# A change to a kernel

A Trainium2 kernel in raw Bass. Each change is traced through the code before it is run; then its result is given, and at the end why.

## The inputs

From the reference program:

~~~python
kernel_name = 'mk_xattn_ffn_d1_seqx_r4_12f050'
~~~

The reference program's inputs, by name, type and shape:

~~~text
x: float32 [8, 256, 512]
ctx_2048: float32 [8, 256, 512]
L0_xattn_time_decay: float32 [512]
L0_xattn_time_first: float32 [512]
L0_ffn_gate_kernel: float32 [512, 8]
L0_ffn_wi_0: float32 [8, 512, 512]
L0_ffn_wi_1: float32 [8, 512, 512]
L0_ffn_wo: float32 [8, 512, 512]
~~~

## The kernel

This version passes the check below. Parts that the changes do not touch are left out, as marked.

~~~python
from contextlib import ExitStack
import concourse.bass as bass
from concourse import mybir
P = 128
B, T, C = 8, 256, 512
NTOK = B * T
NT = NTOK // P
NC = C // P
GT = 4
NG = NT // GT
GW = GT * P
EX, M = 8, 512
# ... lines 13 to 15 left out
CT = 5
# ... lines 17 to 19 left out
JT = NT
OOB = NTOK
OV = max(n * min(JT - CT, JT) if 2 * n <= 4 else (2 * NTOK + n * (P - 1)) // P - CT * n
         for n in range(1, EX + 1) if n <= 2 or (2 * NTOK + n * (P - 1)) // P - CT * n > 0)
F32, F32R = mybir.dt.float32, mybir.dt.float32r
BF16, I32, U32 = mybir.dt.bfloat16, mybir.dt.int32, mybir.dt.uint32
ALU, ACT, AX = mybir.AluOpType, mybir.ActivationFunctionType, mybir.AxisListType
def build(nc, x, ctx, decay, first, gate, wi0, wi1, wo, out):
    weights = [w.rearrange("e (k p) m -> e p k m", p=P) for w in (wi0, wi1, wo)]
# ... lines 29 to 33 left out
    with ExitStack() as keep:
        def sb(name, shape, dt=F32, stack=keep):
            return stack.enter_context(nc.sbuf_tensor(name, shape, dt))
        def sem(name):
            return keep.enter_context(nc.semaphore(name))
        raw = sb("raw", [P, 3, NK, M])
# ... lines 40 to 47 stand in the diff
        acc = sb("acc", [P, CT, C])
        idx = sb("idx", [P, 2, CT], I32)
        tiles_over = sb("tiles_over", [P, 1], I32)
        over_expert = sb("over_expert", [P, OV], I32)
        over_column = sb("over_column", [P, OV], I32)
        over_iota = sb("over_iota", [P, OV])
# ... lines 54 to 65 stand in the diff
        decay_row = sa("decay_row", [P, NC, GW])
        f1 = sa("f1", [P, 2, GW])
        f2 = sa("f2", [P, 4, GW])
        vs = sa("vs", [P, 2, GW])
        g1 = sa("g1", [P, 2, GW])
# ... lines 71 to 73 left out
        Y = sa("Y", [P, NC, GW])
        XN = sa("XN", [P, GT, C])
        XNT = sa("XNT", [P, 2, NC, P])
# ... lines 77 to 82 left out
        ve2 = sa("ve2", [P, GT]); q0 = sa("q0", [P, GT]); qa = sa("qa", [P, GT]); qb = sa("qb", [P, GT])
# ... lines 84 to 86 left out
        gk = sa("gk", [P, NC, EX])
        iota8 = sa("iota8", [P, EX])
        tok = sa("tok", [P, NT], I32)
        lg = sa("lg", [P, GT, EX]); m8 = sa("m8", [P, GT, 8]); i8 = sa("i8", [P, GT, 8], U32)
        idxf = sa("idxf", [P, GT, 2]); dlt = sa("dlt", [P, GT]); e2 = sa("e2", [P, GT])
        e2p = sa("e2p", [P, GT]); p1 = sa("p1", [P, GT])
        oh = sa("oh", [P, GT, 2, EX]); ohr = sa("ohr", [P, GT, 2, EX])
        msk = sa("msk", [P, GT, EX], BF16)
# ... lines 95 to 102 stand in the diff
        def sbb(name, shape, dt=F32):
            return sb(name, shape, dt, phase_b)
# ... lines 105 to 114 left out
        def sc(name, shape, dt=F32):
            return sb(name, shape, dt, phase_c)
        o_idx = sc("o_idx", [P, 2], I32)
        o_x = sc("o_x", [P, C]); o_acc = sc("o_acc", [P, C]); o_xt = sc("o_xt", [P, NK, P])
# ... lines 119 to 126 stand in the diff
        blank_made = sem("blank_made"); table_blank = sem("table_blank")
        const_made = sem("const_made"); ident_made = sem("ident_made")
# ... lines 129 to 133 left out
        f2_made = sem("f2_made")
        vs_made = sem("vs_made")
# ... lines 136 to 145 left out
        x1_made = sem("x1_made")
# ... lines 147 to 149 left out
        ln2 = sem("ln2"); ln2_act = sem("ln2_act")
# ... lines 151 to 153 left out
        xnt_made = sem("xnt_made")
        gated = sem("gated")
        route = sem("route")
        mask_made = sem("mask_made"); delta_made = sem("delta_made"); e2_made = sem("e2_made")
        ranked = sem("ranked")
        ranks_read = sem("ranks_read")
        rows_made = sem("rows_made")
        rec_stored = sem("rec_stored")
        row_init = sem("row_init")
        totals_made = sem("totals_made")
# ... lines 164 to 178 left out
        fin_made = sem("fin_made")
        acc_loaded = [sem(f"acc_loaded{j}") for j in range(CT)]
        acc_stored = [sem(f"acc_stored{j}") for j in range(CT)]
        over_made = sem("over_made"); over_ready = sem("over_ready")
        o_w = sem("o_w"); o_copied = sem("o_copied"); o_xin = sem("o_xin"); o_ain = sem("o_ain")
        o_xturn = sem("o_xturn"); o_xtm = sem("o_xtm"); o_h01 = sem("o_h01"); o_sm = sem("o_sm")
        o_hm = sem("o_hm"); o_hturn = sem("o_hturn"); o_htm = sem("o_htm"); o_out = sem("o_out")
# ... lines 186 to 192 stand in the diff
        @block.sync
        def _(sp):
            for g in range(NG):
                sp.dma_start(X[:, g * GT:(g + 1) * GT, :], x_in[:, g * GT:(g + 1) * GT, :]).then_inc(x_loaded[g], 16)
                if g == 0:
                    sp.dma_start(td[:, :], decay).then_inc(small_loaded, 16)
                    sp.dma_start(tf[:, :], first).then_inc(small_loaded, 16)
                    sp.dma_start(gk[:, :, :], gate).then_inc(small_loaded, 16)
# ... lines 201 to 226 left out
            sp.wait_ge(rec_stored, 16 * 2 * GT * (NG + 1))
            sp.wait_ge(x1_stored, 16 * NT)
            sp.sem_inc(phase_a_done, 1)
            sp.dma_start(lists[:, 0:EX * JT, :].rearrange("p (e j) w -> p e (j w)", e=EX),
                         table.rearrange("(e p j) w -> p e (j w)", e=EX, p=P)).then_inc(lists_loaded, 16)
            sp.wait_ge(xh_made, FT)
            with sp.Fori(1, EX) as e:
                for m in range(3):
                    sp.wait_ge(wl_made, (e - 1) * 3 * NK + NK * (m + 1))
                    sp.dma_start(raw[:, m, :, :], weights[m][e]).then_inc(raw_loaded[m], 16)
            sp.wait_ge(over_ready, 1)
            over = sp.value_load(tiles_over[0:1, 0:1], min_val=0, max_val=OV)
            with sp.If(over > 0):
                with sp.Fori(0, OV) as k:
                    sp.wait_ge(o_fin, k + 1)
                    e = sp.value_load(over_expert[0:1, bass.ds(k, 1)], min_val=0, max_val=EX - 1)
                    for m in range(3):
                        sp.dma_start(raw[:, m, :, :], weights[m][e]).then_inc(o_w, 16)
        @block.gpsimd
        def _(pool):
            for s_, n in ((f2_made, 2), (vs_made, 2), (b_scanned, 2), (den_made, 2),
# ... lines 248 to 250 left out
                pool.sem_inc(s_, n)
            pool.memset(ident[:, :], 0.0).then_inc(ident_made, 1)
            pool.wait_ge(ident_made, 1)
            pool.affine_select(out=ident[:, :], in_=ident[:, :], compare_op=ALU.not_equal, fill=1.0, base=0,
                               pattern=[[-1, P]], channel_multiplier=1).then_inc(ident_made, 1)
            pool.memset(before[:, :], 1.0).then_inc(const_made, 1)
            pool.memset(ones[:, :], 1.0)
            pool.memset(blank[:, :, 0], OOB).then_inc(blank_made, 1)
# ... lines 259 to 266 stand in the diff
            pool.iota(tok[:, :], [[P, NT]], base=0, channel_multiplier=1)
            pool.iota(over_iota[:, :], [[1, OV]], base=0, channel_multiplier=0, allow_small_or_imprecise_dtypes=True)
            pool.memset(ones8[:, :], 1.0)
            pool.iota(iota8[:, :], [[1, EX]], base=0, channel_multiplier=0, allow_small_or_imprecise_dtypes=True)
            pool.wait_ge(const_made, 1)
# ... lines 272 to 278 stand in the diff
                                            rec[:, j, c, :], None, bounds_check=last_entry,
                                            oob_is_err=False).then_inc(rec_stored, 16)
            last_entry, last_token = pool.to_reg(EX * NTOK - 1), pool.to_reg(NTOK - 1)
            def first_steps(s, c):
# ... lines 283 to 285 left out
                pool.tensor_copy(Y[:, c, 0:GW:T], vs[:, c % 2, 0:GW:T]).then_inc(first_made, 1)
            def unit(s, c):
# ... lines 288 to 297 left out
                pool.tensor_tensor(fv, fv, sv, ALU.add).then_inc(den_made, 1)
            def group(s, stores, more):
                first_steps(s, 0)
                first_steps(s, 1)
                if stores:
                    pool.wait_ge(row_init, 2)
                    pool.wait_ge(rows_made, s)
                    apart(pool)
                    store_entries(range(0, 3))
# ... lines 307 to 330 stand in the diff
            def gather_x(p, i):
# ... lines 332 to 368 left out
                expert(p, 1, False)
            expert(EX // 2 - 1, 0, False)
            expert(EX // 2 - 1, 1, True)
            pool.wait_ge(over_ready, 1)
            over = pool.value_load(tiles_over[0:1, 0:1], min_val=0, max_val=OV)
            with pool.If(over > 0):
                with pool.Fori(0, OV) as k:
                    pool.wait_ge(o_fin, k + 1)
                    col = pool.value_load(over_column[0:1, bass.ds(k, 1)], min_val=0, max_val=EX * JT)
# ... lines 378 to 393 left out
        def _(act):
# ... lines 395 to 405 left out
            def exponentials(s, c):
                un = s * NC + c
                act.wait_ge(k_turned, un + 1)
                act.wait_ge(b_scanned, un + 1)
                act.activation(f1[:, c % 2, :], bank[c % 2][:, :], ACT.Exp, bias=ub1[:, c:c + 1])
                act.wait_ge(y_made, un + 1)
                act.activation(f2[:, c, :], bank[c % 2][:, :], ACT.Exp, bias=ub2[:, c:c + 1]).then_inc(f2_made, 1)
                act.wait_ge(v_turned, un + 1)
                act.wait_ge(first_made, un + 1)
                act.activation(vs[:, c % 2, :], bank[2 + c % 2][:, :], ACT.Copy).then_inc(vs_made, 1)
            def inverse(s, c):
                un = s * NC + c
                fv = f2[:, c, :].rearrange("p (b t) -> p b t", t=T)[:, :, 1:T]
                act.wait_ge(den_made, un + 3)
                act.activation(fv, fv, ACT.Ln).then_inc(ln_made, 1)
                act.wait_ge(ln_made, un + 1)
                act.activation(fv, fv, ACT.Exp, scale=-1.0).then_inc(rden_made, 1)
            def normalise(g):
                for j in range(GT):
                    t = g * GT + j
                    act.activation(K[:, j, :], X[:, t, :], ACT.Identity, bias=nm1[:, bass.ds(t, 1)],
                                   scale=rs1[:, bass.ds(t, 1)]).then_inc(k_ready, 1)
            def normalised(b):
                act.wait_ge(xn_free, b + 1)
                act.wait_ge(ln2, (b + 1) * (LN1_STEPS + 2))
                for j in range(GT):
                    act.activation(XN[:, j, :], X[:, b * GT + j, :], ACT.Identity, bias=nm2[:, j:j + 1],
                                   scale=rs2[:, j:j + 1]).then_inc(xn_made, 1)
            def turned_norm(b, tiles):
                for j in tiles:
                    t = b * GT + j
                    act.wait_ge(xn_turned, t + 1)
# ... lines 438 to 494 stand in the diff
                r, j, tt = i // CT, i % CT, p * 2 * CT + i
                act.wait_ge(xg_turned, tt + 3)
                act.activation(xth[r][:, :, j * P:(j + 1) * P], bank[6 + i % 2].rearrange("p (k n) -> p k n", n=P),
# ... lines 498 to 536 left out
                expert(p, 1, False)
            expert(EX // 2 - 1, 0, False)
            expert(EX // 2 - 1, 1, True)
            act.wait_ge(over_ready, 1)
            over = act.value_load(tiles_over[0:1, 0:1], min_val=0, max_val=OV)
            with act.If(over > 0):
                with act.Fori(0, OV) as k:
                    act.wait_ge(o_xturn, k + 1)
                    act.activation(o_xt[:, :, :], bank[6].rearrange("p (k n) -> p k n", n=P), ACT.Copy).then_inc(o_xtm, 1)
                    act.wait_ge(o_h01, k + 1)
                    act.activation(o_s[:, :], bank[0][:, :], ACT.Silu).then_inc(o_sm, 1)
                    act.wait_ge(o_hturn, k + 1)
                    act.activation(o_ht[:, :, :], bank[7].rearrange("p (k n) -> p k n", n=P), ACT.Copy).then_inc(o_htm, 1)
        @block.vector
        def _(dve):
            def inv_sqrt(v, start, a, b, c, r, sem_, base, n):
# ... lines 553 to 567 left out
            def ln1_sums(t0, t1, n):
                for t in range(t0, t1):
                    dve.wait_ge(ln1_stat, t + 1)
                    apart(dve)
                    ins = dve.bn_aggr(mv1[:, t, :], stat1[:, t, :])
                ins.then_inc(ln1_sum, 1)
                dve.wait_ge(ln1_sum, n + 1)
                dve.tensor_scalar(ve[:, t0:t1], mv1[:, t0:t1, 1], EPS, None, ALU.add).then_inc(ln1, 1)
            def ln1_finish(t0, t1, n):
                w = slice(t0, t1)
                dve.wait_ge(ln1_act, 2 * n + 2)
                dve.wait_ge(ln1, n * (LN1_STEPS + 2) + 1)
                inv_sqrt(ve[:, w], r0[:, w], na[:, w], nb[:, w], ncf[:, w], rs1[:, w], ln1,
                         n * (LN1_STEPS + 2) + 1, NT)
# ... lines 582 to 593 stand in the diff
            dve.sem_inc(rows_made, 1)
            for g in range(1, NG):
                ln1_stats(g)
            def finish_y(s, c):
                un = s * NC + c
                yv, nv, rv = (z.rearrange("p (b t) -> p b t", t=T)[:, :, 1:T]
                              for z in (Y[:, c, :], g2[:, c % 2, :], f2[:, c, :]))
                dve.wait_ge(num_made, un + 1)
                dve.wait_ge(rden_made, un + 1)
                if c == 0:
                    dve.wait_ge(y_turned, s * GT + 1)
                dve.tensor_tensor(yv, nv, rv, ALU.mult).then_inc(y_made, 1)
            def scans(s, c):
                un, q = s * NC + c, c % 2
                dve.wait_ge(f2_made, un + 3)
                dve.wait_ge(vs_made, un + 3)
                dve.tensor_tensor(g1[:, q, :], f1[:, q, :], vs[:, q, :], ALU.mult).then_inc(g1_made, 1)
                dve.wait_ge(den_made, un + 1)
                dve.tensor_tensor_scan(st_b[:, q, 1:GW], decay_row[:, c, 0:GW - 1], f1[:, q, 0:GW - 1], 0.0,
                                       ALU.mult, ALU.add).then_inc(b_scanned, 1)
                dve.wait_ge(g1_made, un + 1)
                dve.tensor_tensor_scan(st_a[:, q, 1:GW], decay_row[:, c, 0:GW - 1], g1[:, q, 0:GW - 1], 0.0,
                                       ALU.mult, ALU.add).then_inc(a_scanned, 1)
            def numerator(s, c):
                un, q = s * NC + c, c % 2
                gv, av = (z.rearrange("p (b t) -> p b t", t=T)[:, :, 1:T] for z in (g2[:, q, :], st_a[:, q, :]))
                dve.wait_ge(g2_made, un + 1)
                dve.wait_ge(a_scanned, un + 1)
# ... lines 622 to 685 stand in the diff
                            apart(dve)
                            dve.bn_stats(stat2[:, i, :], X[:, b * GT + i, :]).then_inc(stat2_made, 1)
            def ln2_sums(b):
                for j in range(GT):
                    dve.wait_ge(stat2_made, b * GT + j + 1)
                    apart(dve)
                    ins = dve.bn_aggr(mv2[:, j, :], stat2[:, j, :])
                ins.then_inc(mv2_made, 1)
                dve.wait_ge(mv2_made, b + 1)
                dve.tensor_scalar(ve2[:, :], mv2[:, :, 1], EPS, None, ALU.add).then_inc(ln2, 1)
            def ln2_finish(b):
                dve.wait_ge(ln2_act, b * 2 + 2)
                dve.wait_ge(ln2, b * (LN1_STEPS + 2) + 1)
# ... lines 699 to 731 stand in the diff
            numerator(0, 0)
# ... lines 733 to 752 stand in the diff
                dve.wait_ge(xh_made, tt + 1)
                dve.tensor_tensor(xtl[r][:, :, j * P:(j + 1) * P], bank[6 + i % 2].rearrange("p (k n) -> p k n", n=P),
                                  xth[r][:, :, j * P:(j + 1) * P].bitcast(F32), ALU.subtract).then_inc(xl_made, 1)
# ... lines 756 to 802 left out
            with dve.Fori(0, EX // 2 - 1) as p:
                expert(p, 0, False)
# ... lines 805 to 836 stand in the diff
                    dve.wait_ge(o_sm, k + 1)
                    dve.wait_ge(o_h01, k + 1)
                    dve.wait_ge(o_copied, k * 3 + 3)
                    dve.tensor_tensor(o_h[:, :], bank[2][:, :], o_s[:, :], ALU.mult).then_inc(o_hm, 1)
                    dve.wait_ge(o_out, k + 1)
                    dve.wait_ge(o_ain, k * 16 + 16)
                    dve.scalar_tensor_tensor(o_r[:, :], bank[4][:, :], o_idx.bitcast(F32)[:, 1:2], o_acc[:, :],
                                             ALU.mult, ALU.add).then_inc(o_fin, 1)
        @block.tensor
        def _(pe):
# ... lines 847 to 849 left out
            def turn_kv(s, c):
                un = s * NC + c
                ch = slice(c * P, (c + 1) * P)
                if c == 0:
                    pe.wait_ge(k_ready, s * GT + GT)
                pe.wait_ge(f2_made, un + 1)
                for j in range(GT):
                    ins = pe.transpose(bank[c % 2][:, j * P:(j + 1) * P], K[:, j, ch], ident[:, :])
                ins.then_inc(k_turned, 1)
                if c == 0:
                    pe.wait_ge(v_loaded, s * 16 + 16)
                pe.wait_ge(vs_made, un + 1)
# ... lines 862 to 876 stand in the diff
                t = b * GT + j
                pe.wait_ge(xn_made, t + 1)
                pe.wait_ge(xnt_made, t + 1)
                pe.wait_ge(x1_made, b * GT + GT + 4)
# ... lines 881 to 899 stand in the diff
                    turn_norm(b, 0)
                    turn_norm(b, 1)
                    router(b, 0)
# ... lines 903 to 926 stand in the diff
            def turn_x(p, i):
# ... lines 928 to 930 left out
                for c in range(NK):
                    ins = pe.transpose(bank[6 + i % 2][:, c * P:(c + 1) * P], xg[:, i % 2, c * P:(c + 1) * P],
                                       ident[:, :])
                ins.then_inc(xg_turned, 1)
            def split_product(dst, parts):
                terms = [t for lh_, ll_, rh_, rl_ in parts for t in ((lh_, rh_), (lh_, rl_), (ll_, rh_))]
                for i, (a, b_) in enumerate(terms):
                    ins = pe.matmul(dst, a, b_, start=(i == 0), stop=(i == len(terms) - 1))
# ... lines 939 to 977 left out
            with pe.Fori(0, EX // 2 - 1) as p:
                expert(p, 0, False)
                expert(p, 1, False)
            expert(EX // 2 - 1, 0, False)
            expert(EX // 2 - 1, 1, True)
            pe.wait_ge(fin_made, EX * CT + 2)
            pe.wait_ge(over_ready, 1)
            over = pe.value_load(tiles_over[0:1, 0:1], min_val=0, max_val=OV)
            with pe.If(over > 0):
                with pe.Fori(0, OV) as k:
                    pe.wait_ge(o_xin, k * 16 + 16)
                    for c in range(NK):
                        ins = pe.transpose(bank[6][:, c * P:(c + 1) * P], o_x[:, c * P:(c + 1) * P], ident[:, :])
                    ins.then_inc(o_xturn, 1)
                    pe.wait_ge(o_xtm, k + 1)
                    pe.wait_ge(o_w, k * 48 + 48)
                    for m in range(2):
                        for c in range(NK):
                            ins = pe.matmul(bank[2 * m][:, :], o_xt[:, c, :], raw[:, m, c, :],
# ... lines 997 to 999 left out
                    for c in range(NK):
                        ins = pe.transpose(bank[7][:, c * P:(c + 1) * P], o_h[:, c * P:(c + 1) * P], ident[:, :])
# ... lines 1002 to 1029 left out
~~~

## The check

Each version is built for the chip and then run in the instruction-level simulator with its race detector on. The run must end, and the outputs must be finite and agree with the reference within bounds. A version can fail by a data race, a semaphore race, a deadlock, NaN or inf, wrong values, a read of memory that it has not written, or a refusal by the build. The simulator fills memory that was never written with NaN and refuses most reads of bytes that still belong to an earlier tile.

## Change 1, to the kernel above

~~~diff
--- before.py
+++ after.py
@@ -40,8 +40,6 @@
         wh = [sb("wh0", [P, 3, NK, M], F32R), None]
         wl = [sb("wl0", [P, 3, NK, M], F32R), None]
         ident = sb("ident", [P, P])
-        before = sb("before", [P, P], BF16)
-        ones = sb("ones", [P, P], BF16)
         lists = sb("lists", [P, EX * JT + 1, 2], I32)
         totals = sb("totals", [P, EX])
         xg = sb("xg", [P, 2, C])
@@ -54,12 +52,14 @@
         ones8 = sb("ones8", [P, EX])
         cnt_b = sb("cnt_b", [P, EX], I32); cnt_t = sb("cnt_t", [P, EX], I32)
         cnt_f = sb("cnt_f", [P, EX]); extra = sb("extra", [P, EX]); extra_sum = sb("extra_sum", [P, EX])
-        past = sb("past", [P, OV, EX]); past_n = sb("past_n", [P, OV, EX])
+        past = sb("past", [P, OV, EX])
         past_experts = sb("past_experts", [P, OV]); past_tiles = sb("past_tiles", [P, OV])
         over_j = sb("over_j", [P, OV]); over_c = sb("over_c", [P, OV]); over_d = sb("over_d", [P, OV])
         phase_a = ExitStack()
         def sa(name, shape, dt=F32):
             return sb(name, shape, dt, phase_a)
+        before = sa("before", [P, P], BF16)
+        ones = sa("ones", [P, P], BF16)
         X = sa("X", [P, NT, C])
         K = sa("K", [P, GT, C])
         V = sa("V", [P, GT, C])
@@ -95,8 +95,8 @@
         cum = sa("cum", [P, GT + 1, EX], BF16)
         rk = sa("rk", [P, GT, 2]); rki = sa("rki", [P, GT, 2], I32); lo7 = sa("lo7", [P, GT, 2], I32)
         hi4 = sa("hi4", [P, GT, 2], I32); ebs = sa("ebs", [P, GT, 2], I32); lh = sa("lh", [P, GT, 2], I32)
-        row = sa("row", [P, GT, 2], I32)
-        rec = sa("rec", [P, GT, 2, 2], I32)
+        rows = [sa(f"rows{i}", [P, GT, 2], I32) for i in range(2)]
+        recs = [sa(f"recs{i}", [P, GT, 2, 2], I32) for i in range(2)]
         blank = sa("blank", [P, P, 2], I32)
         phase_a.close()
         phase_b = ExitStack()
@@ -119,8 +119,8 @@
         o_s = sc("o_s", [P, M]); o_h = sc("o_h", [P, M]); o_ht = sc("o_ht", [P, NK, P]); o_r = sc("o_r", [P, C])
         phase_c.close()
         bank = [keep.enter_context(nc.psum_tensor(f"bank{i}", [P, 512], F32)) for i in range(8)]
-        logits = bank[6][:, 0:GT * EX].rearrange("p (j e) -> p j e", e=EX)
-        ranks = bank[6][:, 64:64 + GT * EX].rearrange("p (j e) -> p j e", e=EX)
+        logits, ranks = ([bank[i][:, at:at + GT * EX].rearrange("p (j e) -> p j e", e=EX) for i in (6, 7)]
+                         for at in (0, 64))
         x_loaded = [sem(f"x_loaded{g}") for g in range(NG)]
         small_loaded = sem("small_loaded")
         v_loaded = sem("v_loaded")
@@ -186,7 +186,7 @@
         o_fin = sem("o_fin"); o_sto = sem("o_sto")
         waits_ended = sem("waits_ended")
         LN1_STEPS = 4
-        ROUTE_STEPS = 21
+        ROUTE_STEPS, ROUTE_STEPS_HALF = 21, 19
         def apart(engine):
             engine.sem_inc(waits_ended, 1)
         block = keep.enter_context(nc.Block())
@@ -259,8 +259,8 @@
             pool.memset(blank[:, :, 1], 0).then_inc(blank_made, 1)
             pool.memset(lists[:, EX * JT, 0:1], OOB)
             pool.memset(lists[:, EX * JT, 1:2], 0)
-            pool.memset(row[:, :, :], EX * NTOK).then_inc(row_init, 1)
-            pool.memset(rec[:, :, :, :], 0).then_inc(row_init, 1)
+            pool.memset(rows[0][:, :, :], EX * NTOK).then_inc(row_init, 1)
+            pool.memset(recs[0][:, :, :, :], 0).then_inc(row_init, 1)
             pool.memset(cum[:, 0, :], 0.0)
             pool.memset(xg[:, :, :], 0.0).then_inc(b_cleared, 1)
             pool.memset(acc[:, :, :], 0.0).then_inc(b_cleared, 1)
@@ -272,7 +272,8 @@
             pool.affine_select(out=before[:, :], in_=before[:, :], compare_op=ALU.is_gt, fill=0.0, base=0,
                                pattern=[[1, P]], channel_multiplier=-1).then_inc(const_made, 1)
             pool.wait_ge(table_blank, 16)
-            def store_entries(n):
+            def store_entries(n, last=0):
+                row, rec = rows[last], recs[last]
                 for i in n:
                     j, c = i // 2, i % 2
                     pool.indirect_dma_start(table, bass.IndirectOffsetOnAxis(ap=row[:, j, c:c + 1], axis=0),
@@ -307,24 +308,29 @@
                 unit(s, 2)
                 first_steps(s, 2)
                 if stores:
-                    store_entries(range(3, 6))
+                    store_entries(range(3, 4))
                 unit(s, 3)
                 first_steps(s, 3)
                 if stores:
-                    store_entries(range(6, 2 * GT))
+                    store_entries(range(4, 6))
                 if more:
                     unit(s + 1, 0)
+                if stores:
+                    store_entries(range(6, 8))
+                if more:
                     unit(s + 1, 1)
+                if stores:
+                    store_entries(range(8, 2 * GT))
             unit(0, 0)
             unit(0, 1)
             group(0, False, True)
             with pool.Fori(1, NG - 1) as s:
                 group(s, True, True)
             group(NG - 1, True, False)
-            for g in (NG - 2, NG - 1):
-                pool.wait_ge(rows_made, g + 2)
+            for k, n, last in ((NG, range(2 * GT), 0), (NG + 1, range(GT), 1), (NG + 2, range(GT, 2 * GT), 1)):
+                pool.wait_ge(rows_made, k)
                 apart(pool)
-                store_entries(range(2 * GT))
+                store_entries(n, last)
             pool.wait_ge(b_cleared, 2)
             pool.wait_ge(lists_loaded, 16)
             lists_e = lists[:, 0:EX * JT, :].rearrange("p (e j) w -> p e j w", e=EX)
@@ -438,57 +444,62 @@
                     act.wait_ge(gated, t + 1)
                     act.activation(XNT[:, j % 2, :, :], bank[4 + j % 2].rearrange("p (k n) -> p k n", n=P),
                                    ACT.Copy).then_inc(xnt_made, 1)
-            def group(s, front, back, more):
+            def ln2_start(b):
+                act.wait_ge(ln2, b * (LN1_STEPS + 2) + 1)
+                act.activation(lnv2[:, :], ve2[:, :], ACT.Ln).then_inc(ln2_act, 1)
+                act.wait_ge(ln2_act, b * 2 + 1)
+                act.activation(q0[:, :], lnv2[:, :], ACT.Exp, scale=-0.5).then_inc(ln2_act, 1)
+            def weights(k, w=slice(0, GT)):
+                act.wait_ge(delta_made, k + 1)
+                act.activation(e2[:, w], dlt[:, w], ACT.Exp).then_inc(e2_made, 1)
+            def group(s, back, more):
                 b = s - 1
-                if front:
-                    inverse(s, 0)
-                    inverse(s, 1)
-                    exponentials(s, 2)
+                inverse(s, 0)
+                inverse(s, 1)
+                exponentials(s, 2)
                 if not back:
                     act.wait_ge(ln1, 2 * (LN1_STEPS + 2))
                 if more:
                     act.wait_ge(k_turned, (s + 1) * NC)
                     normalise(s + 1)
                 if back:
-                    act.wait_ge(ln2, b * (LN1_STEPS + 2) + 1)
-                    act.activation(lnv2[:, :], ve2[:, :], ACT.Ln).then_inc(ln2_act, 1)
-                    act.wait_ge(ln2_act, b * 2 + 1)
-                    act.activation(q0[:, :], lnv2[:, :], ACT.Exp, scale=-0.5).then_inc(ln2_act, 1)
-                if front:
-                    exponentials(s, 3)
-                if front:
-                    inverse(s, 2)
+                    ln2_start(b)
+                exponentials(s, 3)
                 if back:
                     normalised(b)
+                inverse(s, 2)
                 if more:
                     exponentials(s + 1, 0)
                 if back:
                     turned_norm(b, (0, 1))
-                if front:
-                    inverse(s, 3)
+                inverse(s, 3)
                 if more:
                     exponentials(s + 1, 1)
                 if back:
                     turned_norm(b, (2, 3))
-                if back:
-                    act.wait_ge(delta_made, b + 1)
-                    act.activation(e2[:, :], dlt[:, :], ACT.Exp).then_inc(e2_made, 1)
+                if not more:
+                    ln2_start(s)
+                    normalised(s)
+                if back:
+                    weights(b)
             first_inv_sqrt(r0[:, 0:GT], lnv[:, 0:GT], ve[:, 0:GT], 0)
             act.wait_ge(ln1, LN1_STEPS + 2)
             normalise(0)
             exponentials(0, 0)
             exponentials(0, 1)
             first_inv_sqrt(r0[:, GT:NT], lnv[:, GT:NT], ve[:, GT:NT], 1)
-            group(0, True, False, True)
+            group(0, False, True)
             with act.Fori(1, NG - 1) as s:
-                group(s, True, True, True)
-            group(NG - 1, True, True, False)
-            group(NG, False, True, False)
+                group(s, True, True)
+            group(NG - 1, True, False)
+            turned_norm(NG - 1, range(GT))
+            weights(NG - 1, slice(0, GT // 2))
+            weights(NG, slice(GT // 2, GT))
             for n in range(3 * NK):
                 if n % NK == 0:
                     act.wait_ge(raw_loaded[n // NK], 16)
                 act.activation(wh[0][:, n // NK, n % NK, :], raw[:, n // NK, n % NK, :], ACT.Copy).then_inc(wh_made, 1)
-            act.wait_ge(e2_made, NG)
+            act.wait_ge(e2_made, NG + 1)
             act.sem_inc(phase_a_done, 1)
             act.wait_ge(phase_a_done, 4)
             def x_high(p, i):
@@ -582,12 +593,12 @@
                 dve.scalar_tensor_tensor(nm1[:, w], mv1[:, w, 0], -1.0, rs1[:, w], ALU.mult, ALU.mult).then_inc(ln1, 1)
             ln1_stats(0)
             ln1_sums(0, GT, 0)
+            ln1_finish(0, GT, 0)
             dve.wait_ge(decay_exp, 2)
             dve.wait_ge(dve_prologue, 1)
             for c in range(NC):
                 last = dve.tensor_scalar(decay_row[:, c, :], decay_row[:, c, :], dd[:, c:c + 1], None, ALU.mult)
             last.then_inc(dve_prologue, 1)
-            ln1_finish(0, GT, 0)
             dve.wait_ge(dve_prologue, 2)
             dve.memset(decay_row[:, :, T:T + 1], 0.0).then_inc(dve_prologue, 1)
             dve.wait_ge(dve_prologue, 3)
@@ -622,64 +633,72 @@
                 dve.tensor_tensor(gv, gv, av, ALU.add).then_inc(num_made, 1)
             def w_low(h, l, r):
                 return dve.tensor_tensor(l, r, h.bitcast(F32), ALU.subtract)
-            def routing(s):
+            def routing(g, tiles=range(GT), k=None, last=0):
                 n = [0]
+                if k is None:
+                    k, base = g, g * ROUTE_STEPS
+                else:
+                    base = (NG - 1) * ROUTE_STEPS + (k - (NG - 1)) * ROUTE_STEPS_HALF
+                row, rec = rows[last], recs[last]
+                w, nt = slice(tiles.start, tiles.stop), len(tiles)
                 def step(ins):
                     n[0] += 1
                     ins.then_inc(route, 1)
-                    dve.wait_ge(route, s * ROUTE_STEPS + n[0])
-                dve.wait_ge(gated, s * GT + GT + 2)
-                dve.wait_ge(rec_stored, (s + 1) * 16 * 2 * GT)
-                step(dve.tensor_copy(lg[:, :, :], logits))
+                    dve.wait_ge(route, base + n[0])
+                dve.wait_ge(gated, g * GT + tiles.stop + 2)
+                if not last:
+                    dve.wait_ge(rec_stored, (g + 1) * 16 * 2 * GT)
+                step(dve.tensor_copy(lg[:, w, :], logits[last][:, w, :]))
                 apart(dve)
-                for j in range(GT):
+                for j in tiles:
                     ins = dve.max(m8[:, j, :], lg[:, j, :])
                 step(ins)
                 apart(dve)
-                for j in range(GT):
+                for j in tiles:
                     ins = dve.max_index(i8[:, j, :], m8[:, j, :], lg[:, j, :])
                 step(ins)
-                dve.tensor_tensor(dlt[:, :], m8[:, :, 1], m8[:, :, 0], ALU.subtract).then_inc(delta_made, 1)
-                step(dve.tensor_copy(idxf[:, :, :], i8[:, :, 0:2]))
-                step(dve.tensor_tensor(oh[:, :, :, :],
-                                       iota8[:, None, None, :].to_broadcast([P, GT, 2, EX]),
-                                       idxf[:, :, :, None].to_broadcast([P, GT, 2, EX]), ALU.is_equal))
-                step(dve.tensor_tensor(msk[:, :, :], oh[:, :, 0, :], oh[:, :, 1, :], ALU.add))
-                for j in range(GT):
+                dve.tensor_tensor(dlt[:, w], m8[:, w, 1], m8[:, w, 0], ALU.subtract).then_inc(delta_made, 1)
+                step(dve.tensor_copy(idxf[:, w, :], i8[:, w, 0:2]))
+                step(dve.tensor_tensor(oh[:, w, :, :],
+                                       iota8[:, None, None, :].to_broadcast([P, nt, 2, EX]),
+                                       idxf[:, w, :, None].to_broadcast([P, nt, 2, EX]), ALU.is_equal))
+                step(dve.tensor_tensor(msk[:, w, :], oh[:, w, 0, :], oh[:, w, 1, :], ALU.add))
+                for j in tiles:
                     ins = dve.tensor_tensor(cum[:, j + 1, :], cum[:, j, :], msk[:, j, :], ALU.add)
-                    if j < GT - 1:
+                    if j < tiles.stop - 1:
                         step(ins)
                 ins.then_inc(mask_made, 1)
-                step(dve.tensor_scalar(ebs[:, :, :], i8[:, :, 0:2].bitcast(I32), NTOK.bit_length() - 1, None,
+                step(dve.tensor_scalar(ebs[:, w, :], i8[:, w, 0:2].bitcast(I32), NTOK.bit_length() - 1, None,
                                        ALU.logical_shift_left))
-                dve.wait_ge(e2_made, s + 1)
-                step(dve.tensor_scalar(e2p[:, :], e2[:, :], 1.0, None, ALU.add))
-                step(dve.reciprocal(p1[:, :], e2p[:, :]))
+                dve.wait_ge(e2_made, k + 1)
+                step(dve.tensor_scalar(e2p[:, w], e2[:, w], 1.0, None, ALU.add))
+                step(dve.reciprocal(p1[:, w], e2p[:, w]))
                 recf = rec.bitcast(F32)
-                step(dve.tensor_copy(recf[:, :, 0, 1], p1[:, :]))
-                step(dve.tensor_tensor(recf[:, :, 1, 1], p1[:, :], e2[:, :], ALU.mult))
+                step(dve.tensor_copy(recf[:, w, 0, 1], p1[:, w]))
+                step(dve.tensor_tensor(recf[:, w, 1, 1], p1[:, w], e2[:, w], ALU.mult))
                 for q in range(2):
-                    ins = dve.tensor_copy(rec[:, :, q, 0], tok[:, bass.ds(s * GT, GT)])
+                    ins = dve.tensor_copy(rec[:, w, q, 0], tok[:, bass.ds(g * GT + tiles.start, nt)])
                 step(ins)
-                dve.wait_ge(ranked, s + 1)
-                step(dve.tensor_tensor(ohr[:, :, :, :], oh[:, :, :, :],
-                                       ranks[:, :, None, :].to_broadcast([P, GT, 2, EX]), ALU.mult))
-                dve.tensor_copy(cum[:, 0, :], cum[:, GT, :]).then_inc(ranks_read, 1)
-                step(dve.tensor_reduce(rk[:, :, :], ohr[:, :, :, :], AX.X, ALU.add))
-                step(dve.tensor_copy(rki[:, :, :], rk[:, :, :]))
-                step(dve.tensor_scalar(lo7[:, :, :], rki[:, :, :], P - 1, JT.bit_length() - 1,
+                dve.wait_ge(ranked, k + 1)
+                step(dve.tensor_tensor(ohr[:, w, :, :], oh[:, w, :, :],
+                                       ranks[last][:, w, None, :].to_broadcast([P, nt, 2, EX]), ALU.mult))
+                if tiles.stop == GT:
+                    dve.tensor_copy(cum[:, 0, :], cum[:, GT, :]).then_inc(ranks_read, 1)
+                step(dve.tensor_reduce(rk[:, w, :], ohr[:, w, :, :], AX.X, ALU.add))
+                step(dve.tensor_copy(rki[:, w, :], rk[:, w, :]))
+                step(dve.tensor_scalar(lo7[:, w, :], rki[:, w, :], P - 1, JT.bit_length() - 1,
                                        ALU.bitwise_and, ALU.logical_shift_left))
-                step(dve.tensor_scalar(hi4[:, :, :], rki[:, :, :], P.bit_length() - 1, None,
+                step(dve.tensor_scalar(hi4[:, w, :], rki[:, w, :], P.bit_length() - 1, None,
                                        ALU.logical_shift_right))
-                step(dve.tensor_tensor(lh[:, :, :], lo7[:, :, :], hi4[:, :, :], ALU.bitwise_or))
-                dve.tensor_tensor(row[:, :, :], lh[:, :, :], ebs[:, :, :], ALU.bitwise_or).then_inc(rows_made, 1)
-                assert n[0] == ROUTE_STEPS, n[0]
+                step(dve.tensor_tensor(lh[:, w, :], lo7[:, w, :], hi4[:, w, :], ALU.bitwise_or))
+                dve.tensor_tensor(row[:, w, :], lh[:, w, :], ebs[:, w, :], ALU.bitwise_or).then_inc(rows_made, 1)
+                assert n[0] == (ROUTE_STEPS if nt == GT else ROUTE_STEPS_HALF), n[0]
             dve.wait_ge(const_made, 2)
-            def residual(b, tiles):
+            def residual(b, tiles, first_bank=4):
                 for j in tiles:
                     t = b * GT + j
                     dve.wait_ge(y_turned, t + 2)
-                    dve.tensor_tensor(X[:, t, :], X[:, t, :], bank[4 + j][:, :], ALU.add).then_inc(x1_made, 1)
+                    dve.tensor_tensor(X[:, t, :], X[:, t, :], bank[first_bank + j][:, :], ALU.add).then_inc(x1_made, 1)
                     if j % 2:
                         for i in (j - 1, j):
                             dve.wait_ge(x1_made, b * GT + i + 5)
@@ -699,33 +718,33 @@
                 inv_sqrt(ve2[:, :], q0[:, :], qa[:, :], qb[:, :], qc[:, :], rs2[:, :], ln2,
                          b * (LN1_STEPS + 2) + 1, GT)
                 dve.scalar_tensor_tensor(nm2[:, :], mv2[:, :, 0], -1.0, rs2[:, :], ALU.mult, ALU.mult).then_inc(ln2, 1)
-            def group(s, front, back, more):
+            def group(s, back, more):
                 b = s - 1
                 if back:
                     residual(b, (0, 1))
-                if front:
-                    finish_y(s, 0)
-                    numerator(s, 1)
+                finish_y(s, 0)
+                numerator(s, 1)
                 if back:
                     residual(b, (2, 3))
                     ln2_sums(b)
-                if front:
-                    scans(s, 2)
-                    finish_y(s, 1)
-                    numerator(s, 2)
+                finish_y(s, 1)
                 if back:
                     ln2_finish(b)
-                if front:
-                    scans(s, 3)
-                    finish_y(s, 2)
-                    numerator(s, 3)
+                scans(s, 2)
+                numerator(s, 2)
+                scans(s, 3)
+                finish_y(s, 2)
+                numerator(s, 3)
                 if more:
                     scans(s + 1, 0)
-                if front:
-                    finish_y(s, 3)
+                finish_y(s, 3)
                 if more:
                     numerator(s + 1, 0)
                     scans(s + 1, 1)
+                else:
+                    residual(s, range(GT), 0)
+                    ln2_sums(s)
+                    ln2_finish(s)
                 if back:
                     routing(b)
             scans(0, 0)
@@ -733,20 +752,47 @@
             scans(0, 1)
             ln1_sums(GT, NT, 1)
             ln1_finish(GT, NT, 1)
-            group(0, True, False, True)
+            group(0, False, True)
             with dve.Fori(1, NG - 1) as s:
-                group(s, True, True, True)
-            group(NG - 1, True, True, False)
-            group(NG, False, True, False)
-            dve.wait_ge(rows_made, NG + 1)
+                group(s, True, True)
+            group(NG - 1, True, False)
+            routing(NG - 1, range(0, GT // 2), NG - 1, 1)
+            routing(NG - 1, range(GT // 2, GT), NG, 1)
+            dve.wait_ge(rows_made, NG + 2)
             dve.wait_ge(totals_made, 1)
-            dve.tensor_copy(totals[:, :], bank[6][:, 128:128 + EX]).then_inc(over_made, 1)
+            dve.tensor_copy(totals[:, :], bank[7][:, 128:128 + EX]).then_inc(over_made, 1)
             dve.wait_ge(over_made, 1)
             dve.sem_inc(phase_a_done, 1)
             for n in range(3 * NK):
                 m, k = n // NK, n % NK
                 dve.wait_ge(wh_made, n + 1)
                 w_low(wh[0][:, m, k, :], wl[0][:, m, k, :], raw[:, m, k, :]).then_inc(wl_made, 1)
+            n = [1]
+            def step(ins):
+                n[0] += 1
+                ins.then_inc(over_made, 1)
+                dve.wait_ge(over_made, n[0])
+            step(dve.tensor_scalar(cnt_f[:, :], totals[:, :], float(P - 1), None, ALU.add))
+            step(dve.tensor_copy(cnt_b[:, :], cnt_f[:, :]))
+            step(dve.tensor_scalar(cnt_t[:, :], cnt_b[:, :], P.bit_length() - 1, None, ALU.logical_shift_right))
+            step(dve.tensor_copy(cnt_f[:, :], cnt_t[:, :]))
+            step(dve.tensor_scalar(extra[:, :], cnt_f[:, :], -float(CT), 0.0, ALU.add, ALU.max))
+            step(dve.tensor_tensor_scan(extra_sum[:, :], ones8[:, :], extra[:, :], 0.0, ALU.mult, ALU.add))
+            step(dve.tensor_copy(tiles_over[:, :], extra_sum[:, EX - 1:EX]))
+            step(dve.tensor_tensor(past[:, :, :], over_iota[:, :, None].to_broadcast([P, OV, EX]),
+                                   extra_sum[:, None, :].to_broadcast([P, OV, EX]), ALU.is_ge))
+            step(dve.tensor_reduce(past_experts[:, :], past[:, :, :], AX.X, ALU.add))
+            step(dve.tensor_tensor(past[:, :, :], past[:, :, :],
+                                   extra[:, None, :].to_broadcast([P, OV, EX]), ALU.mult))
+            step(dve.tensor_reduce(past_tiles[:, :], past[:, :, :], AX.X, ALU.add))
+            step(dve.tensor_tensor(over_j[:, :], over_iota[:, :], past_tiles[:, :], ALU.subtract))
+            step(dve.scalar_tensor_tensor(over_c[:, :], past_experts[:, :], float(JT), over_j[:, :],
+                                          ALU.mult, ALU.add))
+            step(dve.tensor_scalar(over_d[:, :], over_c[:, :], float(CT), float(EX * JT), ALU.add, ALU.min))
+            step(dve.tensor_copy(over_column[:, :], over_d[:, :]))
+            step(dve.tensor_scalar(over_j[:, :], past_experts[:, :], float(EX - 1), None, ALU.min))
+            step(dve.tensor_copy(over_expert[:, :], over_j[:, :]))
+            dve.sem_inc(over_ready, 1)
             dve.wait_ge(phase_a_done, 4)
             def x_low(p, i):
                 r, j, tt = i // CT, i % CT, p * 2 * CT + i
@@ -805,32 +851,6 @@
                 expert(p, 1, False)
             expert(EX // 2 - 1, 0, False)
             expert(EX // 2 - 1, 1, True)
-            n = [1]
-            def step(ins):
-                n[0] += 1
-                ins.then_inc(over_made, 1)
-                dve.wait_ge(over_made, n[0])
-            step(dve.tensor_scalar(cnt_f[:, :], totals[:, :], float(P - 1), None, ALU.add))
-            step(dve.tensor_copy(cnt_b[:, :], cnt_f[:, :]))
-            step(dve.tensor_scalar(cnt_t[:, :], cnt_b[:, :], P.bit_length() - 1, None, ALU.logical_shift_right))
-            step(dve.tensor_copy(cnt_f[:, :], cnt_t[:, :]))
-            step(dve.tensor_scalar(extra[:, :], cnt_f[:, :], -float(CT), 0.0, ALU.add, ALU.max))
-            step(dve.tensor_tensor_scan(extra_sum[:, :], ones8[:, :], extra[:, :], 0.0, ALU.mult, ALU.add))
-            step(dve.tensor_copy(tiles_over[:, :], extra_sum[:, EX - 1:EX]))
-            step(dve.tensor_tensor(past[:, :, :], over_iota[:, :, None].to_broadcast([P, OV, EX]),
-                                   extra_sum[:, None, :].to_broadcast([P, OV, EX]), ALU.is_ge))
-            step(dve.tensor_tensor(past_n[:, :, :], past[:, :, :],
-                                   extra[:, None, :].to_broadcast([P, OV, EX]), ALU.mult))
-            step(dve.tensor_reduce(past_experts[:, :], past[:, :, :], AX.X, ALU.add))
-            step(dve.tensor_reduce(past_tiles[:, :], past_n[:, :, :], AX.X, ALU.add))
-            step(dve.tensor_tensor(over_j[:, :], over_iota[:, :], past_tiles[:, :], ALU.subtract))
-            step(dve.scalar_tensor_tensor(over_c[:, :], past_experts[:, :], float(JT), over_j[:, :],
-                                          ALU.mult, ALU.add))
-            step(dve.tensor_scalar(over_d[:, :], over_c[:, :], float(CT), float(EX * JT), ALU.add, ALU.min))
-            step(dve.tensor_copy(over_column[:, :], over_d[:, :]))
-            step(dve.tensor_scalar(over_j[:, :], past_experts[:, :], float(EX - 1), None, ALU.min))
-            step(dve.tensor_copy(over_expert[:, :], over_j[:, :]))
-            dve.sem_inc(over_ready, 1)
             over = dve.value_load(tiles_over[0:1, 0:1], min_val=0, max_val=OV)
             with dve.If(over > 0):
                 with dve.Fori(0, OV) as k:
@@ -862,15 +882,19 @@
                 for j in range(GT):
                     ins = pe.transpose(bank[2 + c % 2][:, j * P:(j + 1) * P], V[:, j, ch], ident[:, :])
                 ins.then_inc(v_turned, 1)
-            def turn_y(b):
+            def turn_y(b, first_bank=4):
                 pe.wait_ge(y_made, b * NC + NC + 4)
                 pe.wait_ge(first_made, b * NC + NC + 2)
-                pe.wait_ge(xnt_made, b * GT + 2)
-                pe.wait_ge(ranks_read, b + 1)
+                if first_bank == 4:
+                    pe.wait_ge(xnt_made, b * GT + 2)
+                    pe.wait_ge(ranks_read, b + 1)
+                    pe.wait_ge(x1_made, b * GT + GT)
+                else:
+                    pe.wait_ge(f2_made, NG * NC + 2)
+                    pe.wait_ge(vs_made, NG * NC + 2)
                 for j in range(GT):
-                    pe.wait_ge(x1_made, b * GT + j + 1)
                     for c in range(NC):
-                        ins = pe.transpose(bank[4 + j][:, c * P:(c + 1) * P], Y[:, c, j * P:(j + 1) * P],
+                        ins = pe.transpose(bank[first_bank + j][:, c * P:(c + 1) * P], Y[:, c, j * P:(j + 1) * P],
                                            ident[:, :])
                     ins.then_inc(y_turned, 1)
             def turn_norm(b, j):
@@ -881,19 +905,24 @@
                 for c in range(NC):
                     ins = pe.transpose(bank[4 + j % 2][:, c * P:(c + 1) * P], XN[:, j, c * P:(c + 1) * P], ident[:, :])
                 ins.then_inc(xn_turned, 1)
-            def router(b, j):
+            def router(b, j, last=0):
                 pe.wait_ge(xnt_made, b * GT + j + 3)
+                if j == 0 and not last:
+                    pe.wait_ge(ranks_read, b + 1)
                 for c in range(NC):
-                    ins = pe.matmul(logits[:, j, :], XNT[:, j % 2, c, :], gk[:, c, :],
+                    ins = pe.matmul(logits[last][:, j, :], XNT[:, j % 2, c, :], gk[:, c, :],
                                     start=(c == 0), stop=(c == NC - 1))
                 ins.then_inc(gated, 1)
-            def group(s, front, back, more):
+            def rank(k, w=slice(0, GT), last=0):
+                pe.wait_ge(mask_made, k + 1)
+                pe.matmul(ranks[last][:, w, :], before[:, :], msk[:, w, :], start=True, stop=False)
+                pe.matmul(ranks[last][:, w, :], ones[:, :], cum[:, w, :], start=False, stop=True).then_inc(ranked, 1)
+            def group(s, back, more):
                 b = s - 1
                 if back:
                     turn_y(b)
-                if front:
-                    turn_kv(s, 2)
-                    turn_kv(s, 3)
+                turn_kv(s, 2)
+                turn_kv(s, 3)
                 if more:
                     turn_kv(s + 1, 0)
                 if back:
@@ -903,24 +932,30 @@
                     router(b, 1)
                 if more:
                     turn_kv(s + 1, 1)
+                if not more:
+                    turn_y(s, 0)
                 if back:
                     turn_norm(b, 2)
                     turn_norm(b, 3)
                     router(b, 2)
                     router(b, 3)
                 if back:
-                    pe.wait_ge(mask_made, b + 1)
-                    pe.matmul(ranks, before[:, :], msk[:, :, :], start=True, stop=False)
-                    pe.matmul(ranks, ones[:, :], cum[:, 0:GT, :], start=False, stop=True).then_inc(ranked, 1)
+                    rank(b)
             turn_kv(0, 0)
             turn_kv(0, 1)
-            group(0, True, False, True)
+            group(0, False, True)
             with pe.Fori(1, NG - 1) as s:
-                group(s, True, True, True)
-            group(NG - 1, True, True, False)
-            group(NG, False, True, False)
+                group(s, True, True)
+            group(NG - 1, True, False)
+            turn_norm(NG - 1, 0)
+            for j in range(GT):
+                if j + 1 < GT:
+                    turn_norm(NG - 1, j + 1)
+                router(NG - 1, j, 1)
+            rank(NG - 1, slice(0, GT // 2), 1)
+            rank(NG, slice(GT // 2, GT), 1)
             pe.wait_ge(ranks_read, NG + 1)
-            pe.matmul(bank[6][:, 128:128 + EX], ones[:, :], cum[:, 0, :], start=True, stop=True).then_inc(totals_made, 1)
+            pe.matmul(bank[7][:, 128:128 + EX], ones[:, :], cum[:, 0, :], start=True, stop=True).then_inc(totals_made, 1)
             pe.wait_ge(totals_made, 1)
             pe.sem_inc(phase_a_done, 1)
             pe.wait_ge(over_made, 1)
~~~

### Trace

1. The diff, hunk by hunk.
 - `before`, `ones` move into `phase_a`; `past_n` goes.
 - `row`/`rec` become `rows[0..1]`, `recs[0..1]`.
 - `logits` and `ranks` become pairs in banks 6 and 7.
 - `ROUTE_STEPS_HALF = 19` is new.
 - Pool: `store_entries` takes `last`, stores are spread later, and the tail becomes three rounds.
 - ACT: `ln2_start`, `weights`; the last group also does LN2 of its own tiles.
 - DVE: `ln1_finish` moves earlier; `routing` takes a tile range; `residual` takes a first bank; `ln2_finish` moves before `scans(s, 2)`; the overflow arithmetic moves before `phase_a_done`.
 - PE: `turn_y(s, 0)` uses banks 0-3; the last router and ranks use bank 7; totals move to bank 7.

2. Moved buffers. Do `before` and `ones` outlive phase A? The last reader of `ones` is the totals matmul, that of `before` an earlier PE matmul in the last `rank`, and PE does `wait_ge(totals_made, 1)` before `sem_inc(phase_a_done, 1)`. Closed. Space: two more small tiles (96 bytes per partition), while `past_n` is removed, so there is no growth worth summing.

3. Store counts, with NG = 4, GT = 4. `rows_made` starts at 1 by `dve.sem_inc`. Routing 0, 1, 2 bring it to 4, the two halves to 6. Pool groups 1, 2, 3 wait 1, 2, 3; the tail waits 4, 5, 6; DVE waits `NG + 2` = 6. Stores per group: 0-2, 3, 4-5, 6-7, and `range(8, 8)` is empty. Total 24 + 8 + 4 + 4 = 40, times 16 = 640, equal to sync's `16 * 2 * GT * (NG + 1)`. Does a half read unwritten rows? `range(GT)` gives j = 0, 1 and `range(GT, 2 * GT)` gives j = 2, 3, each written by its half. `rows[1]` needs no initial fill.

4. Route counts. Full: three for top-k, three more to `msk`, three waited `cum`, six through the token copy, six after `ranked`: 21. A half has one waited `cum`: 19. Bases are 63 for k = 3 and 63 + 19 = 82 for k = 4. `ranks_read` is incremented once per full routing and once for the second half: with the start value implied by `NG + 1` it meets PE's wait. `e2_made` reaches 3 + 2 = 5 = `NG + 1`.

5. Can the reordered last group deadlock? DVE `ln2_finish(2)` needs ACT's `ln2_start(2)`, which follows `exponentials(3, 2)` and needs no `scans(3, 2)`. PE `turn_y(3, 0)` needs `finish_y(3, 3)`, which needs `inverse(3, 3)`; ACT reaches that after `turned_norm(2, (0, 1))`, whose transposes PE issued before. DVE `residual(3, ...)` needs only `turn_y(3, 0)`. ACT `ln2_start(3)` follows `turned_norm(2, (2, 3))`, fed by PE after `turn_y(3, 0)`. Routing(2) follows on DVE. No cycle. The increments of `xn_free` are left out.

6. Are banks 0-3 free for `turn_y(3, 0)`? It waits `f2_made` and `vs_made` at 18, which with start value 2 means all 16 ACT reads are done. Are `rs2`, `nm2` overwritten while `normalised(2)` reads them? `ln2_finish(3)` waits `ln2_act` 8, from ACT instructions issued after `normalised(2)`; ACT is a strict FIFO by the Trainium skill page on TensorE. Closed.

7. The overflow block. `over_iota` and `ones8` are written on Pool before the second `const_made`, beside `iota8`; DVE waits `const_made` 2. In `past`, the reduction to `past_experts` now precedes the in-place product, and each `step` waits. `over_made` counts on from 1. The arithmetic itself is closed.

8. Bank 7 in the tail. PE runs `turn_norm(3,0)`, `turn_norm(3,1)`, `router(3,0,1)`, `turn_norm(3,2)`, `router(3,1,1)`, `turn_norm(3,3)`, `router(3,2,1)`, `router(3,3,1)`, all four routers writing `logits[1]` in bank 7. Earlier bank 7 use by `residual(2)` is closed by `x1_made` 20 in `turn_norm`.
 The first half of the last routing waits `dve.wait_ge(gated, g * GT + tiles.stop + 2)` = 12 + 2 + 2 = 16. With start value 2 that is 14 routers, so tiles 12 and 13 only. It then runs `dve.tensor_copy(lg[:, w, :], logits[last][:, w, :])`, a DVE read of bank 7, columns 0-15.

9. Is `router(3, 2, 1)` held until that read ends? Its wait is `pe.wait_ge(xnt_made, b * GT + j + 3)` = 17, met by ACT's copy of tile 14. That copy waits `xn_turned` and `gated` 15, both from PE. The `ranks_read` wait is skipped, since j is 2 and `last` is 1. `turn_norm(3, 3)` waits `xn_made`, `xnt_made` and `x1_made` 20, all met before the half starts on DVE or by ACT alone. No increment issued after the `lg` copy stands in the path. So PE's writes to columns 16-31 of bank 7 are unordered with DVE's read of columns 0-15, on all 128 partitions.

10. Does disjointness of columns excuse it? The Trainium skill's PSUM page states that two engines on one bank and quadrant at once raise `PSUM_COLLISION`, also at different addresses, so the guard must be per bank and quadrant, not per address. In the version before, routing waited for all four routers (`s * GT + GT + 2`), so bank 6 was quiet during the read. That protection is gone for the first half.

11. The rest of bank 7. `rank(3)` waits `mask_made` 4, which follows the first `lg` copy. `rank(4)` waits `mask_made` 5, after the first half's `ohr` read and the second `lg` copy, which waits gated 18. The totals matmul waits `ranks_read`. All ordered, so the pair in step 9 stands alone.

12. Weighing. Counts, deadlock, unwritten reads and values all close. Of the pairs traced, what remains is DVE's read of bank 7 against PE's routers for tiles 14 and 15, unordered on every schedule by semaphores, though overlapping in time only on some. If the detector works per bank, a PSUM bank conflict is forecast; if it works by bytes or by actual overlap, the version would pass.

Verdict before the run: it fails with a data race (chance of passing: 37 in 100).

### Result

The version failed with a data race.

~~~text
PsumBankConflict: PSUM bank conflict (core 0): DVE READ(bank7) and the earlier PE WRITE(bank7) both use PSUM bank 7, partitions 0-31, and nothing orders them: the earlier instruction is PE instruction #322 and engine DVE is only synchronized with PE instructions through #314.
Prior Instruction I-3461 :  PE Matmult out=[dt.float32@bank7_set+16:[[512, 128], [1, 8]]] in=[dt.float32@gk_set+24:[[32, 128], [1, 8]], dt.float32@XNT_set+384:[[1024, 128], [1, 128]]] start_tensor_calc=False stop_tensor_calc=True tile_size=(128, 128) tile_position=(0, 0)  update:S[gated]++1
Current Instruction I-2284 : DVE TensorCopy wait:S[gated]>=16 out=[dt.float32@lg_set:[[32, 128], [1, 16]]] in=[dt.float32@bank7_set:[[512, 128], [1, 16]]]  update:S[route]++1
~~~

## Trying a fix

Steps 8 to 10 found this fault: I-2284, the `lg` copy of tiles 12 and 13, waits `gated` >= 16, while I-3461 is the router of tile 14, writing `bank7_set+16` for increment 17. The late tiles need another bank; bank 6 is free once `ranks_read` reaches 4.

~~~diff
--- before.py
+++ after.py
@@ -649,5 +649,5 @@
                 if not last:
                     dve.wait_ge(rec_stored, (g + 1) * 16 * 2 * GT)
-                step(dve.tensor_copy(lg[:, w, :], logits[last][:, w, :]))
+                step(dve.tensor_copy(lg[:, w, :], logits[int(tiles.stop < GT)][:, w, :]))
                 apart(dve)
                 for j in tiles:
@@ -952,5 +952,7 @@
                 if j + 1 < GT:
                     turn_norm(NG - 1, j + 1)
-                router(NG - 1, j, 1)
+                if j == GT // 2:
+                    pe.wait_ge(ranks_read, NG)
+                router(NG - 1, j, int(j < GT // 2))
             rank(NG - 1, slice(0, GT // 2), 1)
             rank(NG, slice(GT // 2, GT), 1)
~~~

The routers of tiles 14 and 15 now write bank 6, so bank 7 is quiet during the first half's copy. `ranks_read` 4 ends `routing(2)`'s reads of bank 6 and does not depend on the last routers, so no cycle arises. The second half's copy waits `gated` 18, and both ranks stay in bank 7 behind `mask_made`. The start value 1 of `ranks_read` is likely rather than printed, and a later hazard may have been hidden. Chance of passing: 83 in 100.

The patched version passed the check.

The pass confirms the printed patch; no chip ran it. It cures the fault: the routers of tiles 14 and 15 no longer write the bank that the first half reads, and the split routing stays. It adds one ordering: the router of tile 14 now also waits for `routing(2)` to read its ranks in bank 6. That wait was not tested alone, and the start value of `ranks_read` rests on left-out lines.

## Why change 1 failed

The Trainium skill's PSUM page sets the rule: two engines must be kept apart by bank and quadrant, not by bytes. Before the change, routing waited for all four routers of its group, so bank 6 had no router at work during the read. A chip would be harmed whenever the two overlap: the page gives `PSUM_COLLISION` and wrong read data. How often they overlap was not measured.

The trace in hindsight. Steps 8 to 10 decided it, and they hold. The result settles step 12's doubt about the checker: it refuses disjoint columns of one bank, and its message rests on the missing order, not on an overlap in time. Step 5 left the increments of `xn_free` open, and step 4 inferred the start of `ranks_read` from PE's final wait; the patched version, which changes the increments of neither, ran to its end.

To carry over. When a routing pass is split so that a reader starts after half the matmuls, check that the remaining matmuls write another PSUM bank or other 32-partition quadrants of the same bank, or wait for that read; separate columns of one bank do not order them.
